# A change to a kernel

A Trainium2 kernel in raw Bass. Each change is traced through the code before it is run; then its result is given, and at the end why.

## The inputs

From the reference program:

~~~python
kernel_name = 'mk_recurrent_d2_jaxref_r8_4c1522'
~~~

The reference program's inputs, by name, type and shape:

~~~text
L0_attn_x: float32 [8, 512, 256]
L0_attn_Wq: float32 [256, 256]
L0_attn_Wk: float32 [64, 256]
L0_attn_Wv: float32 [64, 256]
L0_attn_Wo: float32 [256, 256]
L0_ffn_W1: float32 [1024, 256]
L0_ffn_W2: float32 [256, 1024]
L0_ffn_W3: float32 [1024, 256]
L1_attn_Wq: float32 [256, 256]
L1_attn_Wk: float32 [256, 256]
L1_attn_Wv: float32 [256, 256]
L1_attn_Wo: float32 [256, 256]
L1_attn_lambda_q1: float32 [8]
L1_attn_lambda_k1: float32 [8]
L1_attn_lambda_q2: float32 [8]
L1_attn_lambda_k2: float32 [8]
L1_attn_subln_weight: float32 [16]
L1_ffn_gate_w: float32 [8, 256]
L1_ffn_gate_bias: float32 [8]
L1_ffn_shared_gw: float32 [704, 256]
L1_ffn_shared_dw: float32 [256, 352]
L1_ffn_up_w: float32 [8, 352, 256]
L1_ffn_down_w: float32 [8, 256, 176]
~~~

## The kernel

This version passes the check below. Parts that the changes do not touch are left out, as marked.

~~~python
import math
from contextlib import ExitStack
import concourse.bass as bass
from concourse import mybir
F32 = mybir.dt.float32
F32R = mybir.dt.float32r
BF16 = mybir.dt.bfloat16
I32 = mybir.dt.int32
ALU = mybir.AluOpType
ACT = mybir.ActivationFunctionType
AX = mybir.AxisListType
P = 128
T = 512
NT = T // P
C = 256
KC = C // P
B = 8
G4 = 4
UNITS = (4, 8)
U0 = (0, UNITS[0])
U_ALL = sum(UNITS)
DH = (16, 8)
DV = 16
NV = (4, 16)
ROWS = (48, 32)
EXP_SCALE = (1.0 / math.sqrt(16), 1.0 / math.sqrt(8))
HT = (8, 14)
J_ALL = sum(HT)
SHARED_T = 3
NE = 8
EH = 176
EPS = 1e-5
LAMBDA_INIT = 0.8 - 0.6 * math.exp(-0.3 * 12)
BIG = 3.0e38
QK_MAX = 1.0e18
RSQRT_MAGIC = 1597463007.0
MROW = P - 1
PACKS = 11
SCORE_PACKS = [(0, g, 1) for g in range(4)] + [(1, g, 1) for g in range(4)] + [(2, 0, 2), (2, 2, 2), (3, 0, 4)]
MAX_PACKS = [(3, g, 1) for g in range(4)] + [(2, g, 1) for g in range(4)] + [(1, 0, 2), (1, 2, 2), (0, 0, 4)]
PACKS_TO = (4, 8, 10, 11)
SLOPES = [float((2.0 ** -0.5) ** (h + 1)) for h in range(16)]
TILE_IN = {1: 2, 2: 4, 3: 6}
TILE_AFTER = {0: 1, 1: 3, 2: 5, 3: 7, 4: 14, 5: 15, 6: 16, 7: 17, 8: 18, 9: 19, 10: 20, 11: 21}
FRONT_TILES = (8, 9, 10, 11, 12, 13)
UP_SLOTS = 3
UP_EARLY = 8
RMS_STEPS = 17
PROJ = [
# ... lines 50 to 52 left out
PASSES = ((0, 0), (0, 1), (1, 0))
UP_STEPS = KC * len(PASSES)
def layer_of(u):
    return 0 if u < UNITS[0] else 1
def last_of_layer(u):
    return u in (UNITS[0] - 1, U_ALL - 1)
def layer_tile(j):
    return (0, j) if j < HT[0] else (1, j - HT[0])
def gate_segments(n):
    r, out = P * n, []
    while r < P * n + P:
        e = r // EH
        m = min(EH * (e + 1), P * n + P) - r
        out.append((e, r - P * n, m))
        r += m
    return out
def gated_layers_kernel(nc, x_in, w0_qk, w0_v, w0_o, w_up, w0_down, w1_qk, w1_v, w1_o, w1_down,
                        w1_gate, gate_bias, lambdas, subln, c_ident, c_hadamard, c_dist, c_causal, out):
    with ExitStack() as ctx:
        def sb(name, shape, dt=F32):
            return ctx.enter_context(nc.sbuf_tensor(name, shape, dt))
        def sem(name):
            s = ctx.enter_context(nc.semaphore(name))
            body_sems.append(s)
            return s
        def clear(sems):
            first, last = sems[0].num, sems[-1].num
            assert last - first + 1 == len(sems)
            nc.sync.sem_clear(range(first, last + 1))
        body_sems = []
        dram = lambda name, shape: nc.dram_tensor(name, shape, F32, kind="Internal").ap()
# ... lines 84 to 99 left out
        dist = sb("dist", [P, T])
# ... lines 101 to 105 left out
        hbuf = sb("hbuf", [P, HT[1], T])
        probs = sb("probs", [P, 2, G4, T])
        slots = probs[:].rearrange("p a g n -> p (a g) n")
        xin = sb("xin", [P, NT, C])
        x = sb("x", [P, NT, C])
        xn = [sb("xn0", [P, NT, C]), sb("xn1", [P, NT, C])]
        xnT = [sb("xnT0", [P, 2, KC, T], F32R), sb("xnT1", [P, 2, KC, T], F32R)]
        v = [sb("v0", [P, NT, NV[0], DV + 1]), sb("v1", [P, NT, NV[1], DV + 1])]
        shared8 = sb("shared8", [P, 2048])
        estrip = shared8[:].rearrange("p (g n) -> p g n", g=G4)
        on = shared8[:].rearrange("p (t h d) -> p t h d", t=NT, h=32)
        o_sb = xn
        oT = slots[:, 6:8, :]
        ot = sb("ot", [P, T])
        tb = sb("tb", [P, T])
        fo = sb("fo", [P, NT, C])
        stats = sb("stats", [P, NT, 6])
        mv = sb("mv", [P, NT, 2])
        rstd = sb("rstd", [P, NT])
# ... lines 125 to 131 left out
        bank = [ctx.enter_context(nc.psum_tensor(f"bank{i}", [P, 512], F32)) for i in range(8)]
        MX, SC, PV, MISC, FB = bank[0:2], bank[2:4], bank[4], bank[5], bank[6:8]
# ... lines 134 to 177 left out
        s_rTc = sem("router_weights_copied")
        s_rimg = sem("router_weights_written")
        s_mp, s_mr, s_mT = two("max_scores_in_psum"), two("max_reduced"), two("max_transposed")
        s_mc, s_mrow = two("max_copied"), two("max_row_loaded")
        s_ring = {u: sem(f"ring_of_unit_{u}_loaded") for u in (0, 1)}
        s_ringn = [sem("ring_even_loaded"), sem("ring_odd_loaded")]
        s_sc = sem("scores_in_psum")
        s_exp = sem("exps_ready")
        s_es = sem("distance_factors_ready")
        s_pm = sem("probs_masked")
        s_pc2 = sem("pool_heads_probs_causal")
        s_pm2 = sem("pool_heads_probs_masked")
        s_pv = sem("pv_done")
        s_ot = sem("pv_copied")
        s_oTp = sem("outputs_transposed")
        s_rd = sem("denominators_inverted")
        s_on = sem("outputs_normalised")
        s_up = [sem(f"up_weights_loaded_{i}") for i in range(UP_SLOTS)]
        s_uppre = [sem(f"next_up_weights_loaded_{i}") for i in range(UP_SLOTS)]
# ... lines 197 to 212 left out
        def stage(i, part):
            return slots[:, 2 * i + part, :]
        def wait_images(eng, l, tiles):
            for i in range(tiles):
                eng.wait_ge(s_img[l][i], 48)
        def mx(u):
            return (0, 0) if u == 0 else (1, u - 1)
        def load_x(sp, t0):
            sp.dma_start(xin[:], x_in[t0, :].rearrange("(t p) c -> p t c", p=P)).then_inc(s_x, 16)
# ... lines 222 to 231 left out
        def ring_load(sp, u):
# ... lines 233 to 242 left out
            else:
                wait_images(sp, 1, 2 if w < 4 else 4)
                for g in range(G4):
                    sp.dma_start(qring[1][32 * g:32 * g + 32, s, g, :].bitcast(F32), q_img[1][4 * w + g]).then_inc(done, 16)
                sp.dma_start(kring[1][:, s, :].bitcast(F32),
                             k_img[1][4 * w:4 * w + 4].rearrange("g r n -> (g r) n")).then_inc(done, 16)
        def wait_ring(eng, u):
            if u == 0:
                eng.wait_ge(s_ring[0], 32)
            elif u >= 2:
                eng.wait_ge(s_ringn[u % 2], 16 * sum(2 if layer_of(i) == 0 else 5 for i in range(2 + u % 2, u + 1, 2)))
        def max_row(sp, u):
            k, n = mx(u)
            sp.wait_ge(s_mc[k], n + 1)
            sp.dma_start(qring[layer_of(u)][MROW:MROW + 1, u % 2, :, :].rearrange("a g (t n) -> a (g t) n", t=NT)
                         .bitcast(F32), mneg[:].bitcast(F32)).then_inc(s_mrow[k], 16)
        def up_load(sp, j, done=None):
            if j > UP_SLOTS:
                sp.wait_ge(s_u, j - UP_SLOTS)
            sp.dma_start(upring[:, j % UP_SLOTS].rearrange("p a h k n -> p (a h k n)").bitcast(F32), up_img[j])\
                .then_inc(done or s_up[j % UP_SLOTS], 16)
        def product(out_ap, a, b, part_a, part_b, first=0, count=KC * len(PASSES)):
            steps = [(k, pa, pb) for k in range(KC) for pa, pb in PASSES]
            for n in range(first, first + count):
                k, pa, pb = steps[n]
                last = nc.tensor.matmul(out_ap, part_a(a, pa, k), part_b(b, pb, k), start=(n == 0),
                                        stop=(n == len(steps) - 1))
            return last
        def pe_turn(pe, l, half):
            pe.wait_ge(s_xn[l], half + 1)
            if half:
                pe.wait_ge(s_xnlo[l], KC)
            for k in range(KC):
                for tt in (2 * half, 2 * half + 1):
                    last = nc.tensor.transpose(MX[k][:, tt * P:(tt + 1) * P], xn[l][:, tt, k * P:(k + 1) * P], ident[:])
            last.then_inc(s_xnTp[l], 1)
        def token_half(half):
            return slice(0, T) if half is None else slice(half * T // 2, (half + 1) * T // 2)
# ... lines 281 to 315 left out
        def pe_max_turn(pe, u):
            k, n = mx(u)
            pe.wait_ge(s_mr[k], PACKS * (n + 1))
            nc.tensor.transpose(MISC[0:G4 * NT, 0:P], nmax[:, u % 2].rearrange("p g t -> p (g t)"), ident[:])\
                .then_inc(s_mT[k], 1)
        def pe_score_pack(pe, u, i):
            l, s = layer_of(u), u % 2
            n = PACKS * u + i
            kt, g0, heads = SCORE_PACKS[i]
            w = T - P * kt
            if n >= 2:
                pe.wait_ge(s_exp, n - 1)
            if i == 0 and u:
                pe.wait_ge(s_mrow[1], 16 * u)
            nc.tensor.matmul(SC[n % 2][:, 0:heads * w].rearrange("p (g n) -> p g n", g=heads),
                             kring[l][:, s, kt * P:(kt + 1) * P],
                             qring[l][:, s, g0:g0 + heads, kt * P:T], start=True, stop=True).then_inc(s_sc, 1)
        def pe_pv(pe, u, kt):
            l = layer_of(u)
            if l == 0:
                pe.wait_ge(s_pm, 2 * (4 * u + kt + 1))
                pe.wait_ge(s_pm2, 4 * u + kt + 1)
            else:
                pe.wait_ge(s_pm, 8 * U0[1] + 4 * (u - U0[1]) + kt + 1)
            if kt == 0 and u:
                pe.wait_ge(s_ot, u)
            for g in range(G4):
                hv = u if l == 0 else 2 * (u - U0[1]) + g // 2
                last = nc.tensor.matmul(PV[32 * g:32 * g + DV + 1, kt * P:T], v[l][:, kt, hv, :],
                                        probs[:, kt % 2, g, 0:T - P * kt], start=(kt == 0),
                                        stop=(kt == NT - 1), skip_group_check=True)
            last.then_inc(s_pv, 1)
        def pe_out_turn(pe, u):
            pe.wait_ge(s_ot, u + 1)
            if not last_of_layer(u):
                pe.wait_ge(s_mc[1], u + 1)
            else:
                pe.wait_ge(s_on, u)
            for tt in range(NT):
                last = nc.tensor.transpose(MISC[:, tt * P:(tt + 1) * P], ot[:, tt * P:(tt + 1) * P], ident[:])
            last.then_inc(s_oTp, 1)
# ... lines 357 to 369 left out
        def pe_up_ahead(pe, half, first=0, count=UP_STEPS):
            product(FB[half][:], upring, xnT[0], lambda w, p, k: w[:, 0, p, half, k, :], lambda t, p, k: t[:, p, k, :],
                    first, count)
        def pe_up_between(pe, j, i, halves=2, packs=PACKS):
            for n in range(UP_STEPS * halves * i // packs, UP_STEPS * halves * (i + 1) // packs):
                pe_up(pe, j + n // (2 * UP_STEPS), n // UP_STEPS % 2, n % UP_STEPS, 1)
        def pe_router(pe, tts):
            for tt in tts:
                last = product(MX[1][:, tt * NE:(tt + 1) * NE], xnT[1], wgate,
                               lambda t, p, k: t[:, p, k, tt * P:(tt + 1) * P], lambda w, p, k: w[:, p, k, :])
            if tt == NT - 1:
                last.then_inc(s_rp, 1)
# ... lines 382 to 397 left out
        def pe_o_turn(pe, l):
            pe.wait_ge(s_on, (UNITS[0], U_ALL)[l])
            if l == 1:
                pe.wait_ge(s_rm, RMS_STEPS)
# ... lines 402 to 406 left out
        def pe_attention_out(pe, l, half):
            pe.wait_ge(s_oTs, 2 * (l + 1))
            for tt in (2 * half, 2 * half + 1):
                for k in range(KC):
                    last = nc.tensor.matmul(SC[half][:, (tt % 2) * C:(tt % 2 + 1) * C], oT[:, k, tt * P:(tt + 1) * P],
                                            wo[l][:, k, :], start=(k == 0), stop=(k == KC - 1))
            last.then_inc(s_so, 1)
        def act_turn(act, l, half):
            for k in range(KC):
                act.wait_ge(s_xnTp[l], half + 1)
                nc.scalar.copy(xnT[l][:, 0, k, half * 256:half * 256 + 256],
                               MX[k][:, half * 256:half * 256 + 256]).then_inc(s_xnhi[l], 1)
        def act_project(act, l, i):
            m = PROJ[l][i][2]
            act.wait_ge(s_pc[l], i + 1)
            nc.scalar.copy(stage(i, 0)[0:m, :].bitcast(F32R), stage(i, 1)[0:m, :]).then_inc(s_phi[l], 1)
        def act_v(act, l):
            act.wait_ge(s_vp[l], 1)
            if l == 0:
                last = nc.scalar.copy(v[0][:, :, :, 0:DV], MX[1][:, 0:256].rearrange("p (t h d) -> p t h d", t=NT, h=4))
            else:
                for i in range(2):
                    last = nc.scalar.copy(v[1][:, 2 * i:2 * i + 2, :, 0:DV],
                                          (PV, MISC)[i][:].rearrange("p (t h d) -> p t h d", t=2, h=16))
            last.then_inc(s_v[l], 1)
        def act_strips(act, u):
            for g in range(G4):
                last = nc.scalar.activation(estrip[:, g, :], dist[:], ACT.Exp, scale=-SLOPES[4 * u + g])
                if u:
                    last.then_inc(s_es, 1)
        def act_max_copy(act, u):
            k, n = mx(u)
            act.wait_ge(s_mT[k], n + 1)
            if n:
                act.wait_ge(s_mrow[1], 16 * n)
            nc.scalar.copy(mneg[:], MISC[0:G4 * NT, 0:P]).then_inc(s_mc[k], 1)
        def act_exps(act, u, i):
            n = PACKS * u + i
            kt, g0, heads = SCORE_PACKS[i]
            w = T - P * kt
            act.wait_ge(s_sc, n + 1)
            if 4 * u + kt >= 2:
                act.wait_ge(s_pv, 4 * u + kt - 1)
            if u == U0[1] and i == 0:
                wait_images(act, 1, 4)
            nc.scalar.activation(probs[:, kt % 2, g0:g0 + heads, 0:w],
                                 SC[n % 2][:, 0:heads * w].rearrange("p (g n) -> p g n", g=heads),
                                 ACT.Exp, scale=EXP_SCALE[layer_of(u)]).then_inc(s_exp, 1)
        def act_tanh(act, j):
            if j:
                act.wait_ge(s_g, j)
                act.wait_ge(s_gu, j)
            if j == HT[0]:
                act.wait_ge(s_fo, 2)
            nc.scalar.activation(tb[:], FB[0][:], ACT.Tanh, scale=0.5).then_inc(s_t, 1)
        def act_tanh_down(act, l, half):
            act.wait_ge(s_dn, 2 * l + half + 1)
            act.wait_ge(s_gu, (HT[0], J_ALL)[l])
            if half:
                act.wait_ge(s_fo, 2 * l + half)
            nc.scalar.activation(tb[:], FB[half][:], ACT.Tanh, scale=0.5).then_inc(s_t, 1)
        def act_pv_copy(act, u):
            act.wait_ge(s_pv, 4 * (u + 1))
            if u:
                act.wait_ge(s_oTp, u)
            nc.scalar.copy(ot[:], PV[:]).then_inc(s_ot, 1)
        def act_o_turn(act, l):
            for k in range(KC):
                act.wait_ge(s_oTt, 2 * l + k + 1)
                nc.scalar.copy(oT[:, k, :], (PV, MISC)[k][:]).then_inc(s_oTs, 1)
        def dve_norm(dve, l, half):
            dve_stats(dve, l, half)
            dve_apply(dve, l, half)
        def dve_stats(dve, l, half):
            src = (xin, x)[l]
            for tt in (2 * half, 2 * half + 1):
                nc.vector.bn_stats(stats[:, tt, :], src[:, tt, :]).then_inc(s_stat[l], 1)
            dve.wait_ge(s_stat[l], 2 * half + 2)
            for tt in (2 * half, 2 * half + 1):
                nc.vector.bn_aggr(mv[:, tt, :], stats[:, tt, :]).then_inc(s_aggr[l], 1)
        def dve_apply(dve, l, half):
            src = (xin, x)[l]
            dve.wait_ge(s_rstd[l], half + 1)
            for tt in (2 * half, 2 * half + 1):
                last = nc.vector.tensor_scalar(xn[l][:, tt, :], src[:, tt, :], mv[:, tt, 0:1], rstd[:, tt:tt + 1],
                                               ALU.subtract, ALU.mult)
            last.then_inc(s_xn[l], 1)
        def pool_norm(pool, l, half):
            tts = slice(2 * half, 2 * half + 2)
            pool.wait_ge(s_aggr[l], 2 * half + 2)
            nc.gpsimd.tensor_scalar(rstd[:, tts], mv[:, tts, 1], EPS, None, ALU.add).then_inc(s_veps[l], 1)
            pool.wait_ge(s_veps[l], half + 1)
            nc.gpsimd.tensor_tensor(rstd[:, tts], rstd[:, tts], minus_half[:, 0:2], ALU.pow).then_inc(s_rstd[l], 1)
        def dve_turn(dve, l, half):
            for k in range(KC):
                dve.wait_ge(s_xnhi[l], 2 * half + k + 1)
                cols = slice(half * 256, half * 256 + 256)
                nc.vector.tensor_tensor(xnT[l][:, 1, k, cols], MX[k][:, cols], xnT[l][:, 0, k, cols].bitcast(F32),
                                        ALU.subtract).then_inc(s_xnlo[l], 1)
# ... lines 506 to 514 left out
        def project_low(engine, eng, l, i):
            m = PROJ[l][i][2]
            eng.wait_ge(s_phi[l], i + 1)
            engine.tensor_tensor(stage(i, 1)[0:m, :].bitcast(F32R), stage(i, 1)[0:m, :], stage(i, 0)[0:m, :],
                                 ALU.subtract).then_inc(s_plo[l], 1)
        def dve_maxima(dve, u, i):
            qt, g0, heads = MAX_PACKS[i]
            w = P * (qt + 1)
            k, before = mx(u)
            n = PACKS * before + i
            dve.wait_ge(s_mp[k], n + 1)
            if i == 0 and before >= 2:
                dve.wait_ge(s_mT[1], before - 1)
            nc.vector.tensor_reduce(nmax[:, u % 2, g0:g0 + heads, qt],
                                    MX[n % 2][:, 0:heads * w].rearrange("p (g n) -> p g n", g=heads),
                                    AX.X, ALU.max, negate=True).then_inc(s_mr[k], 1)
        def dve_distances(dve, u, kt, g):
            w = T - P * kt
            dve.wait_ge(s_exp, PACKS * u + PACKS_TO[kt])
            if u:
                dve.wait_ge(s_es, u)
            pr = probs[:, kt % 2, g, 0:w]
            nc.vector.scalar_tensor_tensor(pr, pr, BIG, estrip[:, g, 0:w], ALU.min, ALU.mult).then_inc(s_pm, 1)
        def pool_distances(pool, u, kt):
            w = T - P * kt
            pool.wait_ge(s_exp, PACKS * u + PACKS_TO[kt])
            if u:
                pool.wait_ge(s_es, u)
            pr = probs[:, kt % 2, 2:4, :]
            nc.gpsimd.affine_select(pr[:, :, 0:P], pr[:, :, 0:P], [[0, 2], [1, P]], ALU.is_ge, 0.0, base=0,
                                    channel_multiplier=-1).then_inc(s_pc2, 1)
            pool.wait_ge(s_pc2, 4 * u + kt + 1)
            nc.gpsimd.tensor_tensor(pr[:, :, 0:w], pr[:, :, 0:w], estrip[:, 2:4, 0:w], ALU.mult).then_inc(s_pm2, 1)
        def dve_gate_half(dve, j):
            dve.wait_ge(s_t, j + 1 + (2 if j >= HT[0] else 0))
            nc.vector.scalar_tensor_tensor(hbuf[:, layer_tile(j)[1], :], tb[:], 1.0, FB[0][:], ALU.add,
                                           ALU.mult).then_inc(s_gu, 1)
        def dve_linear_half(dve, j):
            if j:
                dve.wait_ge(s_u, j)
            dve.wait_ge(s_gu, j + 1)
            h = hbuf[:, layer_tile(j)[1], :]
            nc.vector.scalar_tensor_tensor(h, h, 0.5, FB[1][:], ALU.mult, ALU.mult).then_inc(s_h, 1)
        def dve_down_half(dve, l, half):
            dve.wait_ge(s_t, (HT[0], J_ALL + 2)[l] + half + 1)
            nc.vector.scalar_tensor_tensor(fo[:, 2 * half:2 * half + 2, :].rearrange("p t c -> p (t c)"), tb[:], 1.0,
                                           FB[half][:], ALU.add, ALU.mult).then_inc(s_fo, 1)
        def dve_normalise(dve, u):
            l = layer_of(u)
            dve.wait_ge(s_oTp, u + 1)
            m = MISC[:].rearrange("p (a c) -> p a c", c=32)
            if u:
                dve.wait_ge(s_on, u)
            nc.vector.reciprocal(rden[:], m[:, :, DV]).then_inc(s_rd, 1)
            dve.wait_ge(s_rd, u + 1)
            if l == 0:
                o = o_sb[0][:, :, 64 * u:64 * u + 64].rearrange("p t (g d) -> p t g d", g=G4)
            else:
                w = u - U0[1]
                o = on[:, :, 4 * w:4 * w + 4, :]
            nc.vector.tensor_tensor(
                o, MISC[:].rearrange("p (t g c) -> p t g c", t=NT, g=G4)[:, :, :, 0:DV],
                rden[:].rearrange("p (t g) -> p t g", t=NT).unsqueeze(3).to_broadcast([P, NT, G4, DV]),
                ALU.mult).then_inc(s_on, 1)
        def dve_router(dve):
            sc, scb, top, two_, w, rep = (rt[:, i] for i in range(6))
            dve.wait_ge(s_rsg, 1)
            nc.vector.tensor_scalar(sc, sc, 1.0, 0.5, ALU.add, ALU.mult).then_inc(s_rtk, 1)
            dve.wait_ge(s_rtk, 1)
            nc.vector.tensor_tensor(scb, sc, bias_e[:].unsqueeze(1).to_broadcast([P, NT, NE]), ALU.add).then_inc(s_rtk, 1)
            dve.wait_ge(s_rtk, 2)
            for tt in range(NT):
# ... lines 587 to 594 left out
            dve.wait_ge(s_rtk, 5)
            nc.vector.scalar_tensor_tensor(w, rep, -BIG, sc, ALU.is_equal, ALU.mult).then_inc(s_rtk, 1)
            dve.wait_ge(s_rtk, 6)
            nc.vector.tensor_reduce(rs[:], w, AX.X, ALU.add).then_inc(s_rtk, 1)
            dve.wait_ge(s_rtk, 7)
            nc.vector.reciprocal(rs[:], rs[:]).then_inc(s_rtk, 1)
            dve.wait_ge(s_rtk, 8)
            nc.vector.tensor_tensor(w, w, rs[:].unsqueeze(2).to_broadcast([P, NT, NE]), ALU.mult).then_inc(s_rtk, 1)
        def dve_rms(dve):
            pair = on.rearrange("p t (h two) d -> p (t h) two d", two=2)
# ... lines 605 to 608 left out
            def step(instruction):
                nonlocal n
                n += 1
                instruction.then_inc(s_rm, 1)
                dve.wait_ge(s_rm, n)
# ... lines 614 to 625 left out
            step(nc.vector.tensor_tensor(o3, o3, y.unsqueeze(2).to_broadcast([P, 64, DV]), ALU.mult))
            nc.vector.tensor_tensor(o3, o3, gln[:].unsqueeze(1).to_broadcast([P, 64, DV]), ALU.mult).then_inc(s_rm, 1)
            assert n + 1 == RMS_STEPS
        def dve_update_x(dve, l, half):
# ... lines 630 to 632 left out
            f = fo[:, tts, :].rearrange("p t c -> p (t c)")
            nc.vector.scalar_tensor_tensor(f, SC[half][:], 0.5, f, ALU.mult, ALU.mult).then_inc(s_gx, 1)
            dve.wait_ge(s_gx, 2 * l + half + 1)
            nc.vector.tensor_tensor(x[:, tts, :], (xin, x)[l][:, tts, :], fo[:, tts, :], ALU.add).then_inc(s_xr, 1)
            dve.wait_ge(s_xr, 2 * l + half + 1)
        def act_up_high(act, t):
            s = t % n_ustage
            act.wait_ge(s_uin[s], 16 * (t // n_ustage + 1))
            nc.scalar.copy(hbuf[:, 2 * s, :].bitcast(F32R), hbuf[:, 2 * s + 1, :]).then_inc(s_uhi, 1)
        def dve_up_low(dve, t):
            s = t % n_ustage
            dve.wait_ge(s_uhi, t + 1)
            nc.vector.tensor_tensor(hbuf[:, 2 * s + 1, :].bitcast(F32R), hbuf[:, 2 * s + 1, :], hbuf[:, 2 * s, :],
                                    ALU.subtract).then_inc(s_ulo, 1)
        with nc.Block() as block:
            @block.sync
            def _(sp):
                load_x(sp, slice(0, T))
                small = ((ident[:], c_ident), (hadamard, c_hadamard), (causal_f, c_causal), (dist[:], c_dist),
                         (bias_e[:], gate_bias.partition_broadcast(P)),
                         (lam_in[:].rearrange("p a b -> p (a b)"), lambdas.partition_broadcast(P)),
                         (gln[:], subln.partition_broadcast(P)))
                for dst, src in small:
                    sp.dma_start(dst, src).then_inc(s_small, 16)
                for dst, _, src in raw:
                    sp.dma_start(dst, src.rearrange("p k n -> p (k n)")).then_inc(s_raw, 16)
                sp.dma_start(wdown[0][:], w0_down).then_inc(s_wd, 16)
                sp.wait_ge(s_zero, 1)
                sp.wait_ge(s_qz, 1)
                for s in (0, 1):
                    sp.dma_start(kring[0][MROW:MROW + 1, s, :].bitcast(F32), ones_row[0:1, :]).then_inc(s_kones, 16)
                write_images(sp, 0, range(3))
                ring_load(sp, 0)
                ring_load(sp, 1)
                for j in range(UP_SLOTS):
                    sp.wait_ge(s_uout[j], 16)
                    up_load(sp, j, s_uppre[j])
                max_row(sp, 0)
                wait_images(sp, 0, 3)
                sp.wait_ge(s_ring[1], 32)
                for j in range(UP_SLOTS):
                    sp.wait_ge(s_uppre[j], 16)
                sp.wait_ge(s_mrow[0], 16)
                sp.wait_ge(s_kones, 32)
            @block.gpsimd
            def _(pool):
                for t in range(n_ustage):
                    nc.gpsimd.dma_start(hbuf[:, 2 * t + 1, :], w_up[t]).then_inc(s_uin[t], 16)
                pool.wait_ge(s_zero, 1)
                for half in (0, 1):
                    pool_norm(pool, 0, half)
                nc.gpsimd.memset(qring[0][:].rearrange("p a g n -> p (a g n)").bitcast(F32), 0.0)
                nc.gpsimd.memset(kring[0][:].rearrange("p a n -> p (a n)").bitcast(F32), 0.0).then_inc(s_qz, 1)
                for t in range(J_ALL):
                    s = t % n_ustage
                    pool.wait_ge(s_uhi, t + 1)
                    pool.wait_ge(s_ulo, t + 1)
                    nc.gpsimd.dma_start(up_img[t], hbuf[:, 2 * s:2 * s + 2, :].rearrange("p a n -> p (a n)"))\
                        .then_inc(s_uout[s], 16)
                    if t >= 1 and t + n_ustage - 1 < J_ALL:
                        n = t + n_ustage - 1
                        pool.wait_ge(s_uout[n % n_ustage], 16 * (n // n_ustage))
                        nc.gpsimd.dma_start(hbuf[:, 2 * (n % n_ustage) + 1, :], w_up[n])\
                            .then_inc(s_uin[n % n_ustage], 16)
                    if t in (4, 5):
                        nc.gpsimd.dma_start((q_img, k_img)[t - 4][1][:, 24:32, :], zero_t).then_inc(s_pad, 16)
                    if t in (6, 8, 10):
                        dst, src = ((wo[0], w0_o), (wo[1], w1_o), (wdown[1], w1_down))[t // 2 - 3]
                        nc.gpsimd.dma_start(dst[:], src).then_inc(s_big, 16)
                pool.wait_ge(s_pad, 32)
                nc.gpsimd.dma_start(k_img[1][3:32:4, 31, :], ones_row[0:8, :]).then_inc(s_ones, 16)
                for s in range(n_ustage):
                    pool.wait_ge(s_uout[s], 16 * len(range(s, J_ALL, n_ustage)))
                pool.wait_ge(s_ones, 16)
                pool.wait_ge(s_big, 48)
            @block.tensor
            def _(pe):
                pe.wait_ge(s_small, 16 * 7)
                for half in (0, 1):
                    pe_turn(pe, 0, half)
                pe.wait_ge(s_xnlo[0], 2 * KC)
                pe.wait_ge(s_rlo, len(raw))
                for i in range(3):
                    pe_project(pe, 0, i)
                pe_v(pe, 0)
                wait_ring(pe, 0)
                pe.wait_ge(s_v[0], 1)
                pe.wait_ge(s_mask, 2)
                for i in range(PACKS):
                    pe_max_pack(pe, 0, i)
                pe_max_turn(pe, 0)
                pe.wait_ge(s_uppre[0], 16)
                for half in (0, 1):
                    pe_up_ahead(pe, half)
                nc.tensor.matmul(PV[:], zero_t[:, 0, 0:P], zero_t[:, 0, :], start=True, stop=True)
                pe.wait_ge(s_fw, 14)
                for t in range(HT[0]):
                    if t >= 2:
                        pe.wait_ge(s_hade, t - 1)
                    nc.tensor.matmul(SC[t % 2][:, 0:C], hadamard, tmp8[:, t, :], start=True, stop=True).then_inc(s_had, 1)
            @block.scalar
            def _(act):
                act.wait_ge(s_raw, 16 * len(raw))
                for stage_, w, _ in raw:
                    nc.scalar.copy(w[:, 0].rearrange("p k n -> p (k n)"), stage_).then_inc(s_rhi, 1)
                act_turn(act, 0, 0)
                act_up_high(act, 0)
                act_turn(act, 0, 1)
                act_up_high(act, 1)
                for i in range(3):
                    act_project(act, 0, i)
                    act_up_high(act, 2 + i)
                act.wait_ge(s_v0, 1)
                act_v(act, 0)
                act_strips(act, 0)
                for t in range(5, UP_EARLY):
                    act_up_high(act, t)
                act_max_copy(act, 0)
                for t in range(UP_EARLY, J_ALL):
                    act_up_high(act, t)
                    if t == UP_EARLY + 2:
                        act.wait_ge(s_lam, 3)
                        nc.scalar.activation(lam[:, 2:4], lam[:, 0:2], ACT.Exp).then_inc(s_lamx, 1)
                for t in range(HT[0]):
                    act.wait_ge(s_had, t + 1)
                    nc.scalar.copy(wdown[0][:, t, :], SC[t % 2][:, 0:C]).then_inc(s_hade, 1)
# ... lines 759 to 824 left out
        with nc.Fori(0, B, hint_back_edge=True) as b:
            with nc.Block() as block:
                @block.sync
                def _(sp):
                    def rest_of_unit(u):
                        for j in (TILE_IN.get(u), TILE_AFTER.get(u)):
                            if j is not None and UP_SLOTS < j + 2 < J_ALL:
                                up_load(sp, j + 2)
                        if not last_of_layer(u) and not last_of_layer(u + 1):
                            sp.wait_ge(s_sc, PACKS * (u + 1))
                            ring_load(sp, u + 2)
                        if not last_of_layer(u):
                            max_row(sp, u + 1)
                    up_load(sp, UP_SLOTS)
                    for u in range(UNITS[0]):
                        rest_of_unit(u)
                    up_load(sp, FRONT_TILES[0] + 2)
                    write_images(sp, 1, (0, 1))
                    ring_load(sp, UNITS[0])
                    up_load(sp, FRONT_TILES[1] + 2)
                    ring_load(sp, UNITS[0] + 1)
                    up_load(sp, FRONT_TILES[2] + 2)
                    write_images(sp, 1, (2, 3))
                    for j in FRONT_TILES[3:-1]:
                        up_load(sp, j + 2)
                    max_row(sp, UNITS[0])
                    up_load(sp, FRONT_TILES[-1] + 2)
                    load_x(sp, bass.ds((b + 1) * T, T))
                    for u in range(UNITS[0], U_ALL):
                        rest_of_unit(u)
                    sp.wait_ge(s_u, J_ALL - 1)
                    for j in range(UP_SLOTS):
                        sp.dma_start(upring[:, j].rearrange("p a h k n -> p (a h k n)").bitcast(F32), up_img[j])\
                            .then_inc(s_uppre[j], 16)
                    write_images(sp, 0, range(3))
                    ring_load(sp, 0)
                    ring_load(sp, 1)
                    for half in (0, 1):
                        if half:
                            max_row(sp, 0)
                        sp.wait_ge(s_xr, 3 + half)
                        sp.dma_start(out[bass.ds(b * T + half * T // 2, T // 2), :].rearrange("(t p) c -> p t c", p=P),
                                     x[:, 2 * half:2 * half + 2, :]).then_inc(s_out, 16)
                    wait_images(sp, 0, 3)
                    sp.wait_ge(s_ring[1], 32)
                    for j in range(UP_SLOTS):
                        sp.wait_ge(s_uppre[j], 16)
                    sp.wait_ge(s_mrow[0], 16)
                    sp.wait_ge(s_out, 32)
                @block.tensor
                def _(pe):
                    def unit(u):
                        more = not last_of_layer(u)
                        if more:
                            wait_ring(pe, u + 1)
                        for i in range(PACKS):
                            pe_score_pack(pe, u, i)
                            if more:
                                pe_max_pack(pe, u + 1, i)
                            if more and u in TILE_IN:
                                pe_up_between(pe, TILE_IN[u], i)
                            if u == UNITS[0] - 1 and i < 8:
                                pe_up_between(pe, TILE_IN[u], i, 2, 8)
                            if u == U_ALL - 1 and i < UP_STEPS:
                                pe_up(pe, TILE_AFTER[u], 0, i, 1)
                            if i == 3 and u not in U0:
                                pe_out_turn(pe, u - 1)
                            if i == (7, 5)[layer_of(u)]:
                                pe_pv(pe, u, 0)
                            if u == U_ALL - 1 and i in (5, 8):
                                pe_turn(pe, 0, (5, 8).index(i))
                        pe_pv(pe, u, 1)
                        if more:
                            if u:
                                pe.wait_ge(s_on, u)
                            pe_max_turn(pe, u + 1)
                        if u < U_ALL - 1:
                            pe_up(pe, TILE_AFTER[u], 0)
                        pe_up(pe, TILE_AFTER[u], 1)
                        pe_pv(pe, u, 2)
                        pe_pv(pe, u, 3)
# ... lines 906 to 948 left out
                    pe.wait_ge(s_pc[1], 4)
                    wait_ring(pe, UNITS[0])
                    for i in range(PACKS):
                        pe_max_pack(pe, UNITS[0], i)
# ... lines 953 to 992 left out
                def _(act):
                    def unit(u):
                        for i in range(PACKS):
                            if i == PACKS - 1 and not last_of_layer(u):
                                act_max_copy(act, u + 1)
                            act_exps(act, u, i)
                            if i == 1 and u not in U0:
                                act_pv_copy(act, u - 1)
                            if i == 1 and u == 0:
                                act_tanh(act, 0)
                            if i == 6 and u in TILE_IN:
                                act_tanh(act, TILE_IN[u])
                            if u == U_ALL - 1 and i in (6, 9):
                                act_turn(act, 0, (6, 9).index(i))
                            if u == U_ALL - 1 and i == 7:
                                act_tanh(act, TILE_AFTER[u])
                        if u < U_ALL - 1:
                            act_tanh(act, TILE_AFTER[u])
                        if u < UNITS[0] - 1:
                            act.wait_ge(s_pm, 8 * u + 8)
                            act.wait_ge(s_pm2, 4 * u + 4)
                            act_strips(act, u + 1)
                        if last_of_layer(u):
                            act_pv_copy(act, u)
                    for u in range(UNITS[0]):
                        unit(u)
                    act_tanh_down(act, 0, 0)
                    act_o_turn(act, 0)
                    act_turn(act, 1, 0)
                    act_tanh_down(act, 0, 1)
                    act_turn(act, 1, 1)
                    act_project(act, 1, 0)
                    act_project(act, 1, 1)
                    act.wait_ge(s_rp, 1)
                    nc.scalar.activation(rt[:, 0].rearrange("p t e -> p (t e)"), MX[1][:, 0:NT * NE], ACT.Tanh,
                                         scale=0.5).then_inc(s_rsg, 1)
                    act_v(act, 1)
                    act_tanh(act, FRONT_TILES[0])
                    act_project(act, 1, 2)
                    act_tanh(act, FRONT_TILES[1])
                    act_project(act, 1, 3)
                    act_tanh(act, FRONT_TILES[2])
                    act.wait_ge(s_rT, 1)
                    nc.scalar.copy(gT[:], MISC[0:NE, :]).then_inc(s_rTc, 1)
                    act_tanh(act, FRONT_TILES[3])
                    act_max_copy(act, UNITS[0])
                    for j in FRONT_TILES[4:]:
                        act_tanh(act, j)
                    for u in range(UNITS[0], U_ALL):
                        unit(u)
                    for i in range(3):
                        act_project(act, 0, i)
                    act_v(act, 0)
                    act.wait_ge(s_rm, 1)
                    act_strips(act, 0)
                    act_tanh_down(act, 1, 0)
                    act_o_turn(act, 1)
                    act_tanh_down(act, 1, 1)
                    act.wait_ge(s_mrow[1], 16 * (U_ALL - 1))
                    act_max_copy(act, 0)
                @block.vector
                def _(dve):
                    def unit(u):
                        more = not last_of_layer(u)
                        for i in range(PACKS):
                            if more:
                                dve_maxima(dve, u + 1, i)
                            if layer_of(u) == 0 and i in (4, 5, 8, 9):
                                dve_distances(dve, u, (4, 8).index(i // 4 * 4), i % 2)
                            if i == (6, 4)[layer_of(u)] and u not in U0:
                                dve_normalise(dve, u - 1)
                            if i == 1 and u == 0:
                                dve_gate_half(dve, 0)
                            if i == 2 and u == 0:
                                dve_linear_half(dve, 0)
                            if u in TILE_IN and i == 7:
                                dve_gate_half(dve, TILE_IN[u])
                        if u in TILE_IN:
                            dve_linear_half(dve, TILE_IN[u])
                        if layer_of(u) == 0:
                            for kt in (2, 3):
                                for g in (0, 1):
                                    dve_distances(dve, u, kt, g)
                        dve_gate_half(dve, TILE_AFTER[u])
                        dve_linear_half(dve, TILE_AFTER[u])
                        if last_of_layer(u) and u < U_ALL - 1:
                            dve_normalise(dve, u)
                    for u in range(UNITS[0]):
                        unit(u)
                    dve_down_half(dve, 0, 0)
                    dve_update_x(dve, 0, 0)
                    dve_norm(dve, 1, 0)
# ... lines 1085 to 1136 left out
                def weigh(pool, j):
                    n = j - HT[0] - SHARED_T
                    if n < 0:
                        return
                    pool.wait_ge(s_h, j + 1)
                    pool.wait_ge(s_gr[n % 2], 16 * sum(len(gate_segments(m)) for m in range(n % 2, n + 1, 2)))
                    h = hbuf[:, j - HT[0], :]
                    nc.gpsimd.tensor_tensor(h, h, gring[:, n % 2, :], ALU.mult).then_inc(s_hw, 1)
                def gate_load(pool, j):
                    n = j - HT[0] - SHARED_T
                    if n < 0 or j >= J_ALL:
                        return
                    if n >= 2:
                        pool.wait_ge(s_hw, n - 1)
                    for e, r, m in gate_segments(n):
                        nc.gpsimd.dma_start(gring[r:r + m, n % 2, :],
                                            gate_img[e].partition_broadcast(m)).then_inc(s_gr[n % 2], 16)
                @block.gpsimd
                def _(pool):
                    for u in range(UNITS[0]):
                        for kt in range(NT):
                            pool_distances(pool, u, kt)
                    for half in (0, 1):
                        pool_norm(pool, 1, half)
                    pool.wait_ge(s_plo[1], 2)
                    for i in (2, 3):
                        project_low(nc.gpsimd, pool, 1, i)
                    pool.wait_ge(s_rTc, 1)
                    nc.gpsimd.dma_start(gate_img, gT[:]).then_inc(s_rimg, 16)
                    pool.wait_ge(s_rimg, 16)
                    first = HT[0] + SHARED_T
                    gate_load(pool, first)
                    gate_load(pool, first + 1)
                    for j in FRONT_TILES[:-2]:
                        if j >= first:
                            weigh(pool, j)
                            gate_load(pool, j + 2)
                    for u in range(UNITS[0], U_ALL):
                        if u == U_ALL - 1:
                            for half in (0, 1):
                                pool_norm(pool, 0, half)
                        for kt in range(NT):
                            pool.wait_ge(s_exp, PACKS * u + PACKS_TO[kt])
                            pr = probs[:, kt % 2, :, 0:P]
                            nc.gpsimd.affine_select(pr, pr, [[0, G4], [1, P]], ALU.is_ge, 0.0, base=0,
                                                    channel_multiplier=-1).then_inc(s_pm, 1)
                            if u == UNITS[0] and kt < 2:
                                weigh(pool, FRONT_TILES[kt - 2])
                                gate_load(pool, FRONT_TILES[kt - 2] + 2)
                            if u > UNITS[0] and kt == 0:
                                weigh(pool, TILE_AFTER[u - 1])
                                gate_load(pool, TILE_AFTER[u - 1] + 2)
                    weigh(pool, TILE_AFTER[U_ALL - 1])
                    for i in range(3):
                        project_low(nc.gpsimd, pool, 0, i)
# ... lines 1192 to 1195 left out
def kernel(**inputs):
# ... lines 1197 to 1200 left out
    def chunks(w):
        return np.ascontiguousarray(w.T.reshape(KC, P, -1).transpose(1, 0, 2))
    def up_tiles(gate, lin):
        both = np.stack([gate, lin]).reshape(2, -1, P, KC, P)
        return both.transpose(1, 4, 0, 3, 2).reshape(-1, P, 2 * KC * P)
    def down_tiles(w):
        return np.ascontiguousarray(w.T.reshape(-1, P, C).transpose(1, 0, 2))
    hs = 352
    pad = np.zeros((SHARED_T * P - hs, C), np.float32)
    gw, up, dn = a["L1_ffn_shared_gw"], a["L1_ffn_up_w"], a["L1_ffn_down_w"]
    gate1 = np.concatenate([gw[hs:], pad, up[:, :EH].reshape(-1, C)])
    lin1 = np.concatenate([gw[:hs], pad, up[:, EH:].reshape(-1, C)])
    down1 = np.concatenate([a["L1_ffn_shared_dw"], pad.T, dn.transpose(1, 0, 2).reshape(C, -1)], axis=1)
    had = np.ones((1, 1), np.float32)
    while had.shape[0] < P:
        had = np.block([[had, had], [had, -had]])
    d = np.arange(T)[None, :] - np.arange(P)[:, None]
    dist = np.where(d >= 0, np.sqrt(np.maximum(d, 0)), 1.0e30).astype(np.float32)
    causal = np.where(np.arange(P)[None, :] <= np.arange(P)[:, None], 0.0, -BIG).astype(np.float32)
    xs = a["L0_attn_x"]
    arrays = {
        "x": np.concatenate([xs, xs[-1:]]).reshape(-1, C),
        "w0_qk": chunks(np.concatenate([a["L0_attn_Wq"], a["L0_attn_Wk"]])),
        "w0_v": chunks(a["L0_attn_Wv"]),
        "w0_o": chunks(a["L0_attn_Wo"]),
        "w_up": np.concatenate([up_tiles(a["L0_ffn_W1"], a["L0_ffn_W3"]), up_tiles(gate1, lin1)]),
        "w0_down": down_tiles(a["L0_ffn_W2"]),
# ... lines 1228 to 1241 left out
    args = [nc.dram_tensor("in_" + n, v.shape, mybir.dt.from_np(v.dtype), kind="ExternalInput").ap()
            for n, v in arrays.items()]
    out = nc.dram_tensor("out", (B * T, C), F32, kind="ExternalOutput").ap()
# ... lines 1245 to 1248 left out
~~~

## The check

Each version is built for the chip and then run in the instruction-level simulator with its race detector on. The run must end, and the outputs must be finite and agree with the reference within bounds. A version can fail by a data race, a semaphore race, a deadlock, NaN or inf, wrong values, a read of memory that it has not written, or a refusal by the build. The simulator fills memory that was never written with NaN and refuses most reads of bytes that still belong to an earlier tile.

## Change 1, to the kernel above

~~~diff
--- before.py
+++ after.py
@@ -36,7 +36,9 @@
 RSQRT_MAGIC = 1597463007.0
 MROW = P - 1
 PACKS = 11
-SCORE_PACKS = [(0, g, 1) for g in range(4)] + [(1, g, 1) for g in range(4)] + [(2, 0, 2), (2, 2, 2), (3, 0, 4)]
+SCORE_PACKS = [(0, g, 1) for g in (2, 3, 0, 1)] + [(1, g, 1) for g in (2, 3, 0, 1)] + [(2, 2, 2), (2, 0, 2), (3, 0, 4)]
+BIAS_PACKS = {2: 1, 3: 2, 6: 3, 7: 4, 9: 5, 10: 6}
+POOL_PACKS_TO = (2, 6, 9)
 MAX_PACKS = [(3, g, 1) for g in range(4)] + [(2, g, 1) for g in range(4)] + [(1, 0, 2), (1, 2, 2), (0, 0, 4)]
 PACKS_TO = (4, 8, 10, 11)
 SLOPES = [float((2.0 ** -0.5) ** (h + 1)) for h in range(16)]
@@ -112,7 +114,7 @@
         xnT = [sb("xnT0", [P, 2, KC, T], F32R), sb("xnT1", [P, 2, KC, T], F32R)]
         v = [sb("v0", [P, NT, NV[0], DV + 1]), sb("v1", [P, NT, NV[1], DV + 1])]
         shared8 = sb("shared8", [P, 2048])
-        estrip = shared8[:].rearrange("p (g n) -> p g n", g=G4)
+        estrip = shared8[:].rearrange("p (a g n) -> p a g n", a=2, g=2)
         on = shared8[:].rearrange("p (t h d) -> p t h d", t=NT, h=32)
         o_sb = xn
         oT = slots[:, 6:8, :]
@@ -184,6 +186,7 @@
         s_sc = sem("scores_in_psum")
         s_exp = sem("exps_ready")
         s_es = sem("distance_factors_ready")
+        s_bs = sem("biased_scores_ready")
         s_pm = sem("probs_masked")
         s_pc2 = sem("pool_heads_probs_causal")
         s_pm2 = sem("pool_heads_probs_masked")
@@ -324,7 +327,11 @@
             kt, g0, heads = SCORE_PACKS[i]
             w = T - P * kt
             if n >= 2:
-                pe.wait_ge(s_exp, n - 1)
+                before, j = divmod(n - 2, PACKS)
+                if layer_of(before) == 0 and j in BIAS_PACKS:
+                    pe.wait_ge(s_bs, len(BIAS_PACKS) * before + BIAS_PACKS[j])
+                else:
+                    pe.wait_ge(s_exp, n - 1)
             if i == 0 and u:
                 pe.wait_ge(s_mrow[1], 16 * u)
             nc.tensor.matmul(SC[n % 2][:, 0:heads * w].rearrange("p (g n) -> p g n", g=heads),
@@ -333,10 +340,11 @@
         def pe_pv(pe, u, kt):
             l = layer_of(u)
             if l == 0:
-                pe.wait_ge(s_pm, 2 * (4 * u + kt + 1))
-                pe.wait_ge(s_pm2, 4 * u + kt + 1)
+                pe.wait_ge(s_exp, PACKS * u + PACKS_TO[kt])
+                if kt < NT - 1:
+                    pe.wait_ge(s_pm2, 3 * u + kt + 1)
             else:
-                pe.wait_ge(s_pm, 8 * U0[1] + 4 * (u - U0[1]) + kt + 1)
+                pe.wait_ge(s_pm, 4 * (u - U0[1]) + kt + 1)
             if kt == 0 and u:
                 pe.wait_ge(s_ot, u)
             for g in range(G4):
@@ -430,10 +438,10 @@
                                           (PV, MISC)[i][:].rearrange("p (t h d) -> p t h d", t=2, h=16))
             last.then_inc(s_v[l], 1)
         def act_strips(act, u):
-            for g in range(G4):
-                last = nc.scalar.activation(estrip[:, g, :], dist[:], ACT.Exp, scale=-SLOPES[4 * u + g])
-                if u:
-                    last.then_inc(s_es, 1)
+            for g in (2, 3):
+                last = nc.scalar.activation(estrip[:, u % 2, g - 2, :], dist[:], ACT.Exp, scale=-SLOPES[4 * u + g])
+            if u:
+                last.then_inc(s_es, 1)
         def act_max_copy(act, u):
             k, n = mx(u)
             act.wait_ge(s_mT[k], n + 1)
@@ -444,14 +452,19 @@
             n = PACKS * u + i
             kt, g0, heads = SCORE_PACKS[i]
             w = T - P * kt
-            act.wait_ge(s_sc, n + 1)
-            if 4 * u + kt >= 2:
-                act.wait_ge(s_pv, 4 * u + kt - 1)
+            pr = probs[:, kt % 2, g0:g0 + heads, 0:w]
+            scores = SC[n % 2][:, 0:heads * w].rearrange("p (g n) -> p g n", g=heads)
+            scale = EXP_SCALE[layer_of(u)]
+            biased = layer_of(u) == 0 and i in BIAS_PACKS
+            if not biased:
+                act.wait_ge(s_sc, n + 1)
+                if 4 * u + kt >= 2:
+                    act.wait_ge(s_pv, 4 * u + kt - 1)
             if u == U0[1] and i == 0:
                 wait_images(act, 1, 4)
-            nc.scalar.activation(probs[:, kt % 2, g0:g0 + heads, 0:w],
-                                 SC[n % 2][:, 0:heads * w].rearrange("p (g n) -> p g n", g=heads),
-                                 ACT.Exp, scale=EXP_SCALE[layer_of(u)]).then_inc(s_exp, 1)
+            if biased:
+                act.wait_ge(s_bs, len(BIAS_PACKS) * u + BIAS_PACKS[i])
+            nc.scalar.activation(pr, pr if biased else scores, ACT.Exp, scale=scale).then_inc(s_exp, 1)
         def act_tanh(act, j):
             if j:
                 act.wait_ge(s_g, j)
@@ -528,23 +541,29 @@
             nc.vector.tensor_reduce(nmax[:, u % 2, g0:g0 + heads, qt],
                                     MX[n % 2][:, 0:heads * w].rearrange("p (g n) -> p g n", g=heads),
                                     AX.X, ALU.max, negate=True).then_inc(s_mr[k], 1)
-        def dve_distances(dve, u, kt, g):
+        def dve_bias(dve, u, i):
+            n = PACKS * u + i
+            kt, g0, _ = SCORE_PACKS[i]
             w = T - P * kt
-            dve.wait_ge(s_exp, PACKS * u + PACKS_TO[kt])
-            if u:
-                dve.wait_ge(s_es, u)
-            pr = probs[:, kt % 2, g, 0:w]
-            nc.vector.scalar_tensor_tensor(pr, pr, BIG, estrip[:, g, 0:w], ALU.min, ALU.mult).then_inc(s_pm, 1)
+            dve.wait_ge(s_sc, n + 1)
+            if 4 * u + kt >= 2:
+                dve.wait_ge(s_pv, 4 * u + kt - 1)
+            heads = ((0, 1), range(G4))[kt // 3] if kt > 1 else (g0,)
+            for g in heads:
+                last = nc.vector.scalar_tensor_tensor(probs[:, kt % 2, g, 0:w], dist[:, 0:w],
+                                                      -SLOPES[4 * u + g] / EXP_SCALE[0],
+                                                      SC[n % 2][:, (g - g0) * w:(g - g0 + 1) * w], ALU.mult, ALU.add)
+            last.then_inc(s_bs, 1)
         def pool_distances(pool, u, kt):
             w = T - P * kt
-            pool.wait_ge(s_exp, PACKS * u + PACKS_TO[kt])
+            pool.wait_ge(s_exp, PACKS * u + POOL_PACKS_TO[kt])
             if u:
                 pool.wait_ge(s_es, u)
             pr = probs[:, kt % 2, 2:4, :]
             nc.gpsimd.affine_select(pr[:, :, 0:P], pr[:, :, 0:P], [[0, 2], [1, P]], ALU.is_ge, 0.0, base=0,
                                     channel_multiplier=-1).then_inc(s_pc2, 1)
-            pool.wait_ge(s_pc2, 4 * u + kt + 1)
-            nc.gpsimd.tensor_tensor(pr[:, :, 0:w], pr[:, :, 0:w], estrip[:, 2:4, 0:w], ALU.mult).then_inc(s_pm2, 1)
+            pool.wait_ge(s_pc2, 3 * u + kt + 1)
+            nc.gpsimd.tensor_tensor(pr[:, :, 0:w], pr[:, :, 0:w], estrip[:, u % 2, :, 0:w], ALU.mult).then_inc(s_pm2, 1)
         def dve_gate_half(dve, j):
             dve.wait_ge(s_t, j + 1 + (2 if j >= HT[0] else 0))
             nc.vector.scalar_tensor_tensor(hbuf[:, layer_tile(j)[1], :], tb[:], 1.0, FB[0][:], ALU.add,
@@ -1000,6 +1019,10 @@
                                 act_pv_copy(act, u - 1)
                             if i == 1 and u == 0:
                                 act_tanh(act, 0)
+                            if i == 3 and u < UNITS[0] - 1:
+                                if u:
+                                    act.wait_ge(s_pm2, 3 * u)
+                                act_strips(act, u + 1)
                             if i == 6 and u in TILE_IN:
                                 act_tanh(act, TILE_IN[u])
                             if u == U_ALL - 1 and i in (6, 9):
@@ -1008,10 +1031,6 @@
                                 act_tanh(act, TILE_AFTER[u])
                         if u < U_ALL - 1:
                             act_tanh(act, TILE_AFTER[u])
-                        if u < UNITS[0] - 1:
-                            act.wait_ge(s_pm, 8 * u + 8)
-                            act.wait_ge(s_pm2, 4 * u + 4)
-                            act_strips(act, u + 1)
                         if last_of_layer(u):
                             act_pv_copy(act, u)
                     for u in range(UNITS[0]):
@@ -1055,10 +1074,10 @@
                     def unit(u):
                         more = not last_of_layer(u)
                         for i in range(PACKS):
+                            if layer_of(u) == 0 and i in BIAS_PACKS:
+                                dve_bias(dve, u, i)
                             if more:
                                 dve_maxima(dve, u + 1, i)
-                            if layer_of(u) == 0 and i in (4, 5, 8, 9):
-                                dve_distances(dve, u, (4, 8).index(i // 4 * 4), i % 2)
                             if i == (6, 4)[layer_of(u)] and u not in U0:
                                 dve_normalise(dve, u - 1)
                             if i == 1 and u == 0:
@@ -1069,10 +1088,6 @@
                                 dve_gate_half(dve, TILE_IN[u])
                         if u in TILE_IN:
                             dve_linear_half(dve, TILE_IN[u])
-                        if layer_of(u) == 0:
-                            for kt in (2, 3):
-                                for g in (0, 1):
-                                    dve_distances(dve, u, kt, g)
                         dve_gate_half(dve, TILE_AFTER[u])
                         dve_linear_half(dve, TILE_AFTER[u])
                         if last_of_layer(u) and u < U_ALL - 1:
@@ -1154,7 +1169,7 @@
                 @block.gpsimd
                 def _(pool):
                     for u in range(UNITS[0]):
-                        for kt in range(NT):
+                        for kt in range(NT - 1):
                             pool_distances(pool, u, kt)
                     for half in (0, 1):
                         pool_norm(pool, 1, half)
@@ -1215,7 +1230,7 @@
     while had.shape[0] < P:
         had = np.block([[had, had], [had, -had]])
     d = np.arange(T)[None, :] - np.arange(P)[:, None]
-    dist = np.where(d >= 0, np.sqrt(np.maximum(d, 0)), 1.0e30).astype(np.float32)
+    dist = np.where(d >= 0, np.sqrt(np.maximum(d, 0)), 1.0e38).astype(np.float32)
     causal = np.where(np.arange(P)[None, :] <= np.arange(P)[:, None], 0.0, -BIG).astype(np.float32)
     xs = a["L0_attn_x"]
     arrays = {
~~~

### Trace

1. The diff, hunk by hunk.
- `SCORE_PACKS` puts heads 2,3 first. `BIAS_PACKS` maps packs 2,3,6,7,9,10 to counts 1..6. `POOL_PACKS_TO` is (2,6,9).
- `estrip` becomes two slots of two heads over `shared8`.
- New semaphore `s_bs`.
- `pe_score_pack` waits on `s_bs` or `s_exp` to reuse `SC[n % 2]`.
- `pe_pv`: layer 0 waits on `s_exp` and on `s_pm2` at 3 per unit. Layer 1 drops the `8 * U0[1]` offset of `s_pm`.
- `act_strips` writes slot `u % 2`, heads 2,3, with one `s_es` increment.
- `act_exps` runs in place on `probs` for biased packs.
- `dve_distances` is replaced by `dve_bias` (reads `dist` and `SC`, writes `probs`).
- `pool_distances` covers kt 0..2.
- Strips of u+1 move to i == 3 of unit u, and the two waits after the unit go.
- `dist` uses 1e38 where it is masked.

2. Pack tables. The packs are 0:(0,2,1), 1:(0,3,1), 2:(0,0,1), 3:(0,1,1), 4:(1,2,1), 5:(1,3,1), 6:(1,0,1), 7:(1,1,1), 8:(2,2,2), 9:(2,0,2), 10:(3,0,4). Pool heads of kt 0, 1, 2 are ready after 2, 6 and 9 exps, as `POOL_PACKS_TO` says. `PACKS_TO` (4,8,10,11) still closes each kt. In `dve_bias`, `((0, 1), range(G4))[kt // 3]` gives (0,1) at kt 2 and 0..3 at kt 3; kt 0,1 give one head. With g0 = 0 in packs 9 and 10, the columns are g*w: 0..511 at most, in one bank.

3. Values. Biased: exp(scale*(score - slope*dist/scale)) = exp(scale*score)*exp(-slope*dist), the old product. The column origin is unchanged, since `dist[:, 0:w]` depends only on query minus key inside the block. Does the mask overflow? The largest slope is 0.7071 and `EXP_SCALE[0]` is 0.25, so the factor is 2.83 and the product -2.83e38, inside 3.4e38. After scale 0.25 it is about -7e37 and exp gives 0. At head 13 the factor is 0.03125, so -3.1e36, still far below any ordinary score. kt 3 needs no Pool mask because all four heads carry the bias. Heads 2,3 of kt 0..2 keep `affine_select`, which replaces an inf before the multiply. Values close.

4. Operands. `scalar_tensor_tensor` takes `dist` from SBUF, an immediate, and `SC` from PSUM; the Trainium skill (PSUM page) allows at most one PSUM tensor input on VectorE, and there is one. Output is fp32 SBUF. All are [P, w]. The Pool op reads `probs` and `estrip`, both SBUF. `estrip[:, u % 2, :, 0:w]` is [P,2,w], the shape of `pr[:, :, 0:w]`.

5. SC reuse. Pack n may be written once pack n-2 is consumed. n = 4: j = 2, `s_bs` >= 1, which is bias(0,2). n = 6: j = 4, unbiased, `s_exp` >= 5. n = 11: j = 9, `s_bs` >= 5. n = 12: j = 10, `s_bs` >= 6. n = 44: before = 3, j = 9, 23; n = 45: 24, the total of 4*6. The increment sits on the last DVE instruction of a pack, and the skill calls the VectorE queue strict FIFO, so the earlier head reads precede it. ACT never reads `SC` for a biased pack, so no ACT/DVE meeting on one bank arises from the in-place exp.

6. probs. `dve_bias` waits `s_pv` >= 4u+kt-1. Unit 0 kt 2: 1; unit 1 kt 0: 3; unit 3 kt 3: 14. Each is the PV two blocks earlier, the last reader of that half. Could Pool still be writing there? PV of kt waited `s_pm2` >= 3u+kt+1, so Pool's block is done. For kt 3 the half was kt 1, whose PV waited on Pool's second increment. The ACT exp waits `s_bs` for the DVE write. PV waits `s_exp` for heads 0,1, and `s_pm2` for heads 2,3 of kt 0..2; at kt 3 `s_exp` covers all four. PV(3) of unit u reads half 1 while kt 0 of u+1 fills half 0. For u = 0 kt 0,1 the end of the previous block separates the stage users.

7. estrip. At i == 3 of unit u, slot (u+1)%2 is written; its last reader is Pool in unit u-1. The wait is `s_pm2` >= 3u: u=1 gives 3, u=2 gives 6, all of the earlier units. u=0 writes slot 1, unread so far in this iteration. Strips 0 come from the setup or the previous iteration into slot 0, which unit 0 reads. `s_es` reaches 1, 2, 3 for u = 1, 2, 3, and Pool waits u; the first head's strip is earlier on the same FIFO engine. The removed `s_pm` and `s_pm2` waits protected only strip readers. Does `on` in the same bytes collide? Its first write is `dve_normalise(4)`, after `s_oTp` 5, which follows PV(3,2) with `s_pm2` >= 12, Pool's last strip read. The rewrite of slot 0 after `s_rm` 1 touches a subset of what was written there earlier; the body of `dve_rms` is left out, but the range only shrinks.

8. Counters. `s_pc2` waits 3u+kt+1 with three increments per unit. `s_pm` is now incremented by Pool only in layer 1: 1..4 for unit 4, matching 4*(u-4)+kt+1. No printed wait keeps an old `s_pm` total. Whether a left-out line does cannot be seen. `s_bs` joins `body_sems` through `sem`, between existing ones; the clearing code is left out.

9. Deadlock, unit 0 and onward. DVE i=1 gates tile 0 after ACT's tanh behind exps 0,1, both unbiased, so it closes. DVE i=7 in unit 1 needs tanh(2), behind exp 6, which needs bias 6, issued at DVE i=6. DVE bias 9 needs PV(u,0), issued by PE at i=7 with `s_exp` 4. DVE bias 10 needs PV(u,1), after PE's loop; PE's score 10 needs exp 8, and exp 8 needs only PV(u,0). `pe_max_pack` waits are left out; with two banks pack 10 would need maxima 8, already issued before bias 10. PV(u,1) needs exps up to 7 and Pool kt 1.

10. The tightest loop: ACT at i=10 runs `act_max_copy(u+1)` before exp 10; that needs `pe_max_turn`, which needs maxima 10, which follows bias 10 on DVE, which needs PV(u,1). PV(u,1) precedes `pe_max_turn` on PE and does not need exp 10. The chain is acyclic. ACT's new wait `s_pm2` >= 3u at i=3 needs only exps of unit u-1. PE's pack 1 of u+1 waits bias 10 of u.

11. Layer 1 with the new order: all heads are exp'd from `SC`, and Pool waits `PACKS_TO`, covering any order inside a kt. `wait_images` at u=4, i=0 is kept.

12. Weighing. No fault was found in printed lines. The riskiest access is `dve_bias` overwriting a probs half and reading `SC`, closed by `s_pv` >= 4u+kt-1 and by PE's `s_bs` wait. What remains is a left-out line depending on the old `s_pm` totals. The forecast is a pass.

Verdict before the run: it passes the check (chance of passing: 87 in 100).

### Result

The version passed the check. It also gave the right result on a Trainium2 chip.

## Why change 1 passed

A near version failed with a data race:

~~~text
PsumBankConflict: PSUM bank conflict (core 0): Activation READ(bank3) and the earlier DVE READ(bank3) both use PSUM bank 3, partitions 0-31, and nothing orders them: the earlier instruction is DVE instruction #173 and engine Activation is only synchronized with DVE instructions through #171.
[cut]
~~~

From that version to this one (the hunks that bear on the fault; 6 others are left out):

~~~diff
--- before.py
+++ after.py
@@ -456,5 +457,5 @@
             scale = EXP_SCALE[layer_of(u)]
             biased = layer_of(u) == 0 and i in BIAS_PACKS
-            if not biased or i == PACKS - 1:
+            if not biased:
                 act.wait_ge(s_sc, n + 1)
                 if 4 * u + kt >= 2:
@@ -462,7 +463,4 @@
             if u == U0[1] and i == 0:
                 wait_images(act, 1, 4)
-            if biased and i == PACKS - 1:
-                nc.scalar.activation(pr[:, 2:4], scores[:, 2:4], ACT.Exp, scale=scale)
-                pr = pr[:, 0:2]
             if biased:
                 act.wait_ge(s_bs, len(BIAS_PACKS) * u + BIAS_PACKS[i])
@@ -551,5 +549,5 @@
             if 4 * u + kt >= 2:
                 dve.wait_ge(s_pv, 4 * u + kt - 1)
-            heads = (g0,) if kt < 2 else (0, 1)
+            heads = ((0, 1), range(G4))[kt // 3] if kt > 1 else (g0,)
             for g in heads:
                 last = nc.vector.scalar_tensor_tensor(probs[:, kt % 2, g, 0:w], dist[:, 0:w],
~~~

The easiest place to break is the four-head pack 10, whose scores fill one bank. `dve_bias` reads `SC[n % 2]` for `range(G4)` at kt 3. ACT then runs `nc.scalar.activation(pr, pr if biased else scores, ...)` after `act.wait_ge(s_bs, ...)`, so for a biased pack it reads only `probs` in SBUF. DVE is the bank's only reader, and PE refills it only after `s_bs`, which the last head raises.

The near version split that pack. DVE took `(0, 1)`, while ACT, after `s_sc` and `s_pv` only, ran `nc.scalar.activation(pr[:, 2:4], scores[:, 2:4], ...)`. Its wait on `s_bs` came after that read. In unit 3, where no `act_max_copy` comes before exp 10, both engines thus read one bank with no order between them, though at different columns. The message reports exactly two reads, Activation and DVE, in bank 3. The pair is likely pack 10 of that unit, since n = 11u + 10 is odd there and `SC` is `bank[2:4]`; the message names no pack.

The rule is in the message and in the Trainium skill's PSUM page: two engines may not touch one bank and quadrant at once, reads against reads included. The page measured the error on silicon for that pairing. The near version itself was not run on a chip, as far as the text shows.

The trace in hindsight. The forecast was right. Step 5 decided it: "ACT never reads `SC` for a biased pack" is the very property the near version lacked. Its reuse counts recompute: n = 4 gives 1, n = 11 gives 5, n = 12 gives 6, n = 44 gives 23, n = 45 gives 24. Steps 6, 7 and 10 also recompute. 

Step 7 rested partly on `dve_rms`, step 8 on the clearing code and unseen `s_pm` waits, and step 9 on `pe_max_pack`. Step 6 only asserted that the end of the previous block separates the stage users. The pass settles these doubts for the simulator, and the separate chip run gave the right result.

To carry over. When work on one PSUM bank is split between VectorE and ScalarE, check that a semaphore orders their accesses even if both only read and their columns differ. Having one engine read the bank and hand the other an SBUF copy behind a wait removes the conflict.
